# A change to a kernel

A Trainium2 kernel in raw Bass. Each change is traced through the code before it is run; then its result is given, and at the end why.

## The inputs

The reference program's inputs, by name, type and shape:

~~~text
x: float32 [50000, 128]
src: int32 [25000]
dst: int32 [25000]
edge_attr_32: float32 [25000, 32]
node_vec: float32 [50000]
L0_gnn_mW1: float32 [290, 128]
L0_gnn_mb1: float32 [128]
L0_gnn_mW2: float32 [128, 128]
L0_gnn_mb2: float32 [128]
L0_gnn_uW1: float32 [257, 128]
L0_gnn_ub1: float32 [128]
L0_gnn_uW2: float32 [128, 128]
L0_gnn_ub2: float32 [128]
L0_gnn_ln_gamma: float32 [128]
L0_gnn_ln_beta: float32 [128]
~~~

## The kernel

This version passes the check below. Parts that the changes do not touch are left out, as marked.

~~~python
from contextlib import ExitStack
import concourse.bass as bass
from concourse import mybir
P = 128
H = 128
EDGE_DIM = 32
NODES = 50000
EDGES = 25000
EPS = 1e-5
E_TILES = 4
E_STEP = E_TILES * P
EDGE_STEPS = -(-EDGES // E_STEP)
EDGES_PAD = EDGE_STEPS * E_STEP
N_TILES = 8
N_STEP = N_TILES * P
NODE_STEPS = -(-NODES // N_STEP)
NODES_PAD = NODE_STEPS * N_STEP
DUMMY = NODES_PAD
TABLE_ROWS = NODES_PAD + P
ROW = 1 + H
FEAT = 1 + EDGE_DIM + 1
SRC_ROW = 1 + EDGE_DIM + ROW
RING = 4
NEAR = 1024
SCATTER_LAG = 5
NODE_LAG = 7
ZERO_ROWS = 2048
ZERO_DMAS = NODES_PAD // ZERO_ROWS
CLEAR_ITS = 6
ZERO_REACH = 7
N_PARTS = 9 * N_TILES
PART_GROUPS = 1 + -(-NODE_STEPS // N_TILES)
ZERO_FIRST = 5
assert ZERO_REACH * N_STEP + NEAR <= ZERO_FIRST * ZERO_ROWS
MAGIC = 0x5F3759DF
NEWTON = 3
C_IDENT, C_LOWER, C_DUMMY, C_PLACE = 0, P, 2 * P, 2 * P + 1
EDGE_COLS = EDGES_PAD // P
C_COLS = C_PLACE + EDGE_COLS
WHOLE, EDGES_ONLY, NODES_ONLY = "whole", "edges", "nodes"
def wait(eng, semaphore, count):
    if isinstance(count, int) and count <= 0:
        return
    eng.wait_ge(semaphore, count)
def wait_apart(eng, semaphore, count, passed):
    if isinstance(count, int) and count <= 0:
        return
    eng.wait_ge(semaphore, count)
    eng.sem_inc(passed, 1)
class Step:
    def __init__(self, n, phase, quarter):
        self.n = n
        self.slot = phase % RING
        self.fills4 = quarter + phase // RING
        self.half = phase % 2
        self.fills2 = 2 * quarter + phase // 2
class Iteration:
    def __init__(self, mode, phase, quarter):
        self.mode = mode
        self.phase, self.quarter = phase, quarter
        self.n = RING * quarter + phase
        self.edges, self.nodes = mode != NODES_ONLY, mode != EDGES_ONLY
        self.lag = NODE_LAG if mode == WHOLE else 2
    def _step(self, shift, steps, present):
        n = self.n + shift
        if not present or (isinstance(n, int) and not 0 <= n < steps):
            return None
        return Step(n, self.phase + shift, self.quarter)
    def edge(self, shift):
        return self._step(shift, EDGE_STEPS, self.edges)
    def node(self, shift):
        return self._step(shift - self.lag, NODE_STEPS, self.nodes)
    def edges_upto(self, shift):
        if not self.edges:
            return EDGE_STEPS
        n = self.n + shift + 1
        return min(max(n, 0), EDGE_STEPS) if isinstance(n, int) else n
    def nodes_upto(self, shift):
        if not self.nodes:
            return 0
        n = self.n - self.lag + shift + 1
        return min(max(n, 0), NODE_STEPS) if isinstance(n, int) else n
    def stats_before(self):
        return self.n + (EDGE_STEPS if self.mode == NODES_ONLY else 0)
PIPELINES = {WHOLE: (NODE_LAG + 6, EDGE_STEPS - 2, NODE_STEPS + NODE_LAG + 4),
             EDGES_ONLY: (SCATTER_LAG + 4, EDGE_STEPS - 2, EDGE_STEPS + SCATTER_LAG),
             NODES_ONLY: (8, NODE_STEPS - 2, NODE_STEPS + 6)}
def run_pipeline(eng, mode, body):
    first, last, total = PIPELINES[mode]
    first = -(-first // RING)
    last = last // RING
    for n in range(first * RING):
        body(Iteration(mode, n % RING, n // RING))
    with eng.Fori(first, last) as quarter:
        for phase in range(RING):
            body(Iteration(mode, phase, quarter))
    for n in range(last * RING, total):
        body(Iteration(mode, n % RING, n // RING))
def gnn_layer(nc, rows, ends, dst_place, attr, node_vec, mW1, mb1, mW2, mb2, uW1, ub1, uW2, ub2,
              gamma, beta, consts, out):
    f32, bf16, i32 = mybir.dt.float32, mybir.dt.bfloat16, mybir.dt.int32
    ALU, ACT, AX = mybir.AluOpType, mybir.ActivationFunctionType, mybir.AxisListType
# ... lines 103 to 107 left out
    table = nc.dram_tensor("table", (TABLE_ROWS, H), f32, kind="Internal").ap()
    table_v = table[0:NODES_PAD, :].rearrange("(s p j) f -> s p (j f)", p=P, j=N_TILES)
    ctx = ExitStack()
    with ctx:
        def sb(name, shape, dt=f32):
            return ctx.enter_context(nc.sbuf_tensor(name, shape, dt))
        def pb(name, shape, dt=f32):
            return ctx.enter_context(nc.psum_tensor(name, shape, dt))
        def sem(name):
            return ctx.enter_context(nc.semaphore(name))
        const = sb("const_sb", [P, C_COLS])
        ident, lower = const[:, C_IDENT:C_IDENT + P], const[:, C_LOWER:C_LOWER + P]
        dummy_row, place = const[:, C_DUMMY:C_DUMMY + 1], const[:, C_PLACE:C_PLACE + EDGE_COLS]
        ident_b = sb("ident_b", [P, P], bf16)
        w_src, w_dst, w_feat = sb("w_src", [P, H]), sb("w_dst", [P, H]), sb("w_feat", [FEAT, H])
        w_node, w_agg, w_msg, w_msg_t = sb("w_node", [P, H]), sb("w_agg", [P, H]), sb("w_msg", [P, H]), sb("w_msg_t", [P, H])
        w_fold, w_out = sb("w_fold", [P, H]), sb("w_out", [P, H])
        mb1_col, ub1_col, mb2_col, w_coord_col = (sb(n, [P, 1]) for n in ("mb1_col", "ub1_col", "mb2_col", "w_coord_col"))
        gamma_b, beta_b = sb("gamma_b", [P, 1, H]), sb("beta_b", [P, 1, H])
        bias_rest = sb("bias_rest", [1, 2, 3, H])
        bias_part = sb("bias_part", [1, 2, 3, H], bf16)
        bias_rows = sb("bias_rows", [96, 2, H], bf16)
        ones_rows = sb("ones_rows", [96, P], bf16)
        coord = sb("coord", [P, NODE_STEPS, N_TILES])
        coord_rest = sb("coord_rest", [P, NODE_STEPS, N_TILES])
# ... lines 133 to 145 left out
        dst_in = [sb(f"dst_in{b}", [P, E_TILES, ROW]) for b in range(RING)]
        ends_norm = [sb(f"ends_norm{b}", [P, 2 * E_TILES, H]) for b in range(2)]
        ends_t, feat_t = sb("ends_t", [P, 2 * E_STEP]), sb("feat_t", [FEAT, E_STEP])
        hidden_e, msg, sums = sb("hidden_e", [P, E_STEP]), sb("msg", [P, E_STEP]), [sb(f"sums{b}", [P, E_TILES, H]) for b in range(RING)]
        equal = [sb(f"equal{b}", [P, E_TILES, P]) for b in range(RING)]
        upto, own_off = sb("upto", [P, E_TILES]), sb("own_off", [P, E_TILES])
        row_off = sb("row_off", [P, E_TILES])
        table_row = [sb(f"table_row{b}", [P, E_TILES], i32) for b in range(RING)]
        x_in = [sb(f"x_in{b}", [P, N_TILES, ROW]) for b in range(RING)]
        agg_in = [sb(f"agg_in{b}", [P, N_TILES, H]) for b in range(2)]
        x_norm = [sb(f"x_norm{b}", [P, N_TILES, H]) for b in range(2)]
        x_beta = [sb(f"x_beta{b}", [P, N_TILES, H]) for b in range(RING)]
        h_t, hidden_n = sb("h_t", [P, N_STEP]), sb("hidden_n", [P, N_STEP])
        y_norm = [sb(f"y_norm{b}", [P, N_TILES, H]) for b in range(2)]
        scaled = sb("scaled", [P, N_TILES, H])
        y_out = [sb(f"y_out{b}", [P, N_TILES, H]) for b in range(2)]
        NS = 3 * N_TILES
        stats = sb("stats", [P, NS, 6])
        s_add, s_sub, s_m2, s_m2s, s_sq, var = (
            sb(n, [P, NS]) for n in ("s_add", "s_sub", "s_m2", "s_m2s", "s_sq", "var"))
        guess = sb("guess", [P, NS], i32)
        root = [sb(f"root{n}", [P, NS]) for n in range(NEWTON)]
        root_a, root_b = sb("root_a", [P, NS]), sb("root_b", [P, NS])
        mean = [sb(f"mean{b}", [P, NS]) for b in range(RING)]
        rstd = [sb(f"rstd{b}", [P, NS]) for b in range(RING)]
        minus = [sb(f"minus{b}", [P, NS]) for b in range(RING)]
        ps_t = pb("ps_t", [P, N_STEP])
        ps_hid = pb("ps_hid", [P, N_STEP])
        ps_upd = pb("ps_upd", [P, N_STEP])
        ps_e = pb("ps_e", [P, E_STEP])
        ps_f = pb("ps_f", [P, E_STEP])
        sp_passed, pool_passed = sem("sp_passed"), sem("pool_passed")
        consts_loaded, weights_loaded = sem("consts_loaded"), sem("weights_loaded")
# ... lines 179 to 190 left out
        ends_transposed, ends_copied = sem("ends_transposed"), sem("ends_copied")
        hidden_e_summed, hidden_e_ready = sem("hidden_e_summed"), sem("hidden_e_ready")
        msg_summed, msg_ready = sem("msg_summed"), sem("msg_ready")
        equal_ready, rows_ready, row_ops = sem("equal_ready"), sem("rows_ready"), sem("row_ops")
        sums_summed, sums_ready = sem("sums_summed"), sem("sums_ready")
        scattered = sem("scattered")
        x_beta_ready, x_norm_ready = sem("x_beta_ready"), sem("x_norm_ready")
        x_transposed, x_copied = sem("x_transposed"), sem("x_copied")
        hidden_n_summed, hidden_n_ready = sem("hidden_n_summed"), sem("hidden_n_ready")
        update_summed, y_norm_ready = sem("update_summed"), sem("y_norm_ready")
# ... lines 201 to 203 left out
        def near_flag(eng):
            eng.wait_ge(near_known, 1)
            return eng.value_load(near[0:1, 0:1], min_val=0, max_val=1)
        N_WEIGHTS = 16
        @block.sync
        def _(sp):
# ... lines 210 to 227 left out
            def load_edges(s):
                b = s.slot
                wait_apart(sp, gathered[b], s.fills4 * 32 * E_TILES, sp_passed)
                wait_apart(sp, rows_ready, s.n - RING + 1, sp_passed)
                wait_apart(sp, ends_transposed, s.n - RING + 1, sp_passed)
                sp.dma_start(end_idx[b][:, :, :].rearrange("p t c -> p (t c)"), ends_v[s.n]).then_inc(edge_loaded[b], 16)
                sp.dma_start(dst_row[b][:, :], dst_v[bass.ds(s.n, 1), :].broadcast_to([P, E_STEP])).then_inc(edge_loaded[b], 16)
                sp.dma_start(src_in[b][:, :, 1:1 + EDGE_DIM], attr_v[s.n]).then_inc(edge_loaded[b], 16)
            def load_nodes(k):
                b = k.slot
                wait_apart(sp, x_norm_ready, k.n - RING + 1, sp_passed)
                wait_apart(sp, x_beta_ready, k.n - RING + 1, sp_passed)
                sp.dma_start(x_in[b][:, :, :].rearrange("p j f -> p (j f)"), rows_v[k.n]).then_inc(x_loaded[b], 16)
            def body(it):
                if isinstance(it.n, int) and it.n == 0:
                    for s in (it.edge(0), it.edge(1)):
                        if s:
                            load_edges(s)
                if s := it.edge(2):
                    load_edges(s)
                if isinstance(it.n, int) and it.n == 0:
                    for k in (it.node(0), it.node(1)):
                        if k:
                            load_nodes(k)
                if k := it.node(2):
                    load_nodes(k)
                if k := it.node(0):
                    b = k.half
                    reach = k.n + 2 if it.mode == WHOLE else EDGE_STEPS
                    wait_apart(sp, scattered, 16 * E_TILES * (min(reach, EDGE_STEPS) if isinstance(reach, int) else reach), sp_passed)
                    wait_apart(sp, hidden_n_summed, k.n - 1, sp_passed)
                    sp.dma_start(agg_in[b][:, :, :].rearrange("p j f -> p (j f)"), table_v[k.n]).then_inc(agg_loaded[b], 16)
                if k := it.node(-4):
                    b = k.half
                    wait_apart(sp, out_ready, k.n + 1, sp_passed)
                    sp.dma_start(out_v[k.n], y_out[b][:, :, :].rearrange("p j f -> p (j f)")).then_inc(stored[b], 16)
# ... lines 264 to 272 left out
        def _(pool):
            nc.gpsimd.memset(zeros[:, :], 0.0).then_inc(zeros_made, 1)
            def gather(s, t, side, dst):
                nc.gpsimd.indirect_dma_start(
                    out=dst, out_offset=None, in_=rows,
                    in_offset=bass.IndirectOffsetOnAxis(ap=end_idx[s.slot][:, t, side:side + 1], axis=0),
                ).then_inc(gathered[s.slot], 16)
            def body(it):
                new, old = it.edge(0), it.edge(-SCATTER_LAG)
                if new:
                    wait_apart(pool, edge_loaded[new.slot], (new.fills4 + 1) * 48, pool_passed)
                    wait_apart(pool, ends_norm_ready, new.n - RING + 1, pool_passed)
                    wait_apart(pool, ends_transposed, new.n - RING + 1, pool_passed)
                for t in range(E_TILES):
                    if new:
                        gather(new, t, 0, src_in[new.slot][:, t, 1 + EDGE_DIM:SRC_ROW])
                        gather(new, t, 1, dst_in[new.slot][:, t, :])
                    if old:
                        if t == 0:
                            wait_apart(pool, sums_ready, old.n + 1, pool_passed)
                            wait_apart(pool, rows_ready, old.n + 1, pool_passed)
                            if isinstance(old.n, int) and old.n == 0:
                                pool.wait_ge(zero_first, 16 * (ZERO_FIRST + 1))
                            if isinstance(old.n, int) and old.n == (ZERO_REACH if it.mode == WHOLE else 0):
                                pool.wait_ge(zero_rest, 16 * (ZERO_DMAS - ZERO_FIRST))
                        wait_apart(pool, scattered, 16 * (E_TILES * old.n + t), pool_passed)
                        nc.gpsimd.indirect_dma_start(
                            out=table, out_offset=bass.IndirectOffsetOnAxis(ap=table_row[old.slot][:, t:t + 1], axis=0),
                            in_=sums[old.slot][:, t, :], in_offset=None, compute_op=ALU.add,
                        ).then_inc(scattered, 16)
            flag = near_flag(pool)
            with pool.If(flag > 0):
                run_pipeline(pool, WHOLE, body)
            with pool.Else():
                run_pipeline(pool, EDGES_ONLY, body)
            pool.wait_ge(scattered, 16 * E_TILES * EDGE_STEPS)
        @block.tensor
        def _(pe):
            def cols(t):
                return slice(t * P, (t + 1) * P)
            pe.wait_ge(consts_loaded, 32)
            pe.wait_ge(off_most_ready, 1)
            nc.tensor.transpose(ps_f[0:1, 0:P], off_most[:, :], ident).then_inc(off_row_ready, 1)
            pe.wait_ge(weights_loaded, 16 * N_WEIGHTS)
            nc.tensor.transpose(ps_e[:, 0:P], w_msg[:, :], ident).then_inc(weights_multiplied, 1)
            pe.wait_ge(weights_copied, 1)
            nc.tensor.matmul(ps_hid[:, 0:P], w_msg_t[:, :], w_agg[:, :], start=True, stop=True)
            nc.tensor.matmul(ps_upd[0:1, 0:P], mb2_col[:, :], w_agg[:, :], start=True, stop=True).then_inc(weights_multiplied, 1)
            pe.wait_ge(parts_ready, 1)
            for g in range(PART_GROUPS):
                if g >= 2:
                    pe.wait_ge(parts_copied, g - 1)
                bank = (ps_t[0:N_PARTS, 0:E_STEP] if g % 2 == 0 else ps_t[0:N_PARTS, E_STEP:N_STEP]).bitcast(bf16)
                for j in range(N_TILES):
                    if g == 0:
                        last = nc.tensor.transpose(bank[:, cols(j)], wc_cols[:, j, :, :, :].rearrange("p j a w -> p (j a w)"), ident_b[:, :])
                    elif (k := (g - 1) * N_TILES + j) < NODE_STEPS:
                        last = nc.tensor.transpose(bank[:, cols(j)], coord_part[:, k, :, :, :].rearrange("p j a w -> p (j a w)"), ident_b[:, :])
                last.then_inc(parts_transposed, 1)
            pe.wait_ge(parts_copied, PART_GROUPS)
            pe.wait_ge(setup_ready, 1)
            pe.wait_ge(bias_spread, 1)
            def body(it):
                k, e, old = it.node(0), it.edge(-2), it.edge(-3)
                if k:
                    pe.wait_ge(x_norm_ready, k.n + 1)
                    wait(pe, x_copied, k.n)
                    wait(pe, ends_copied, it.edges_upto(-3))
                    for j in range(N_TILES):
                        last = nc.tensor.transpose(ps_t[:, cols(j)], x_norm[k.half][:, j, :], ident)
                    last.then_inc(x_transposed, 1)
                if old:
                    pe.wait_ge(hidden_e_ready, old.n + 1)
                    for t in range(E_TILES):
                        nc.tensor.matmul(ps_e[:, cols(t)], ones_rows[:, :], bias_rows[:, 0, :], start=True, stop=False)
                        last = nc.tensor.matmul(ps_e[:, cols(t)], hidden_e[:, cols(t)], w_fold[:, :], start=False, stop=True)
                    last.then_inc(msg_summed, 1)
                if e:
                    pe.wait_ge(ends_norm_ready, e.n + 1)
                    wait(pe, ends_copied, e.n)
                    wait(pe, x_copied, it.nodes_upto(0))
                    for t in range(2 * E_TILES):
                        nc.tensor.transpose(ps_t[:, cols(t)], ends_norm[e.half][:, t, :], ident)
                    pe.wait_ge(edge_loaded[e.slot], (e.fills4 + 1) * 48)
                    pe.wait_ge(gathered[e.slot], (e.fills4 + 1) * 32 * E_TILES)
                    pe.wait_ge(feat_joined, e.n + 1)
                    wait(pe, sums_ready, e.n - 1)
                    for t in range(E_TILES):
                        last = nc.tensor.transpose(ps_f[:, cols(t)], src_in[e.slot][:, t, 0:P], ident)
                    last.then_inc(ends_transposed, 1)
                if k:
                    pe.wait_ge(x_copied, k.n + 1)
                    wait(pe, hidden_n_ready, k.n)
                    pe.wait_ge(agg_loaded[k.half], 16 * (k.fills2 + 1))
                    for j in range(N_TILES):
                        if j % E_TILES == 0:
                            bank = slice(j * P, j * P + E_STEP)
                            nc.tensor.matmul(ps_hid[:, bank], w_node[:, :], h_t[:, bank], start=True, stop=False)
                        nc.tensor.matmul(ps_hid[:, cols(j)], wc_rows[:, j, :], coord_t[:, k.n, :], start=False, stop=False)
                        last = nc.tensor.matmul(ps_hid[:, cols(j)], agg_in[k.half][:, j, :], ident, is_transpose=True,
                                                start=False, stop=j % E_TILES == E_TILES - 1)
                    last.then_inc(hidden_n_summed, 1)
                if e:
                    pe.wait_ge(ends_copied, e.n + 1)
                    wait(pe, msg_ready, e.n)
                    nc.tensor.matmul(ps_e[:, :], w_src[:, :], ends_t[:, 0:E_STEP], start=True, stop=False)
                    nc.tensor.matmul(ps_e[:, :], w_dst[:, :], ends_t[:, E_STEP:], start=False, stop=False)
                    nc.tensor.matmul(ps_e[:, :], w_feat[:, :], feat_t[:, :], start=False, stop=True).then_inc(hidden_e_summed, 1)
                if old:
                    pe.wait_ge(msg_ready, old.n + 1)
                    pe.wait_ge(equal_ready, old.n + 1)
                    wait(pe, ends_copied, it.edges_upto(-2))
                    for t in range(E_TILES):
                        last = nc.tensor.matmul(ps_f[:, cols(t)], equal[old.slot][:, t, :], msg[:, cols(t)], start=True, stop=True)
                    last.then_inc(sums_summed, 1)
                if k:
                    pe.wait_ge(hidden_n_ready, k.n + 1)
                    wait(pe, y_norm_ready, k.n)
                    for j in range(N_TILES):
                        nc.tensor.matmul(ps_upd[:, cols(j)], ones_rows[:, :], bias_rows[:, 1, :], start=True, stop=False)
                        nc.tensor.matmul(ps_upd[:, cols(j)], hidden_n[:, cols(j)], w_out[:, :], start=False, stop=False)
                        last = nc.tensor.matmul(ps_upd[:, cols(j)], h_t[:, cols(j)], ident, is_transpose=True, start=False, stop=True)
                    last.then_inc(update_summed, 1)
            flag = near_flag(pe)
            with pe.If(flag > 0):
                run_pipeline(pe, WHOLE, body)
            with pe.Else():
                run_pipeline(pe, EDGES_ONLY, body)
                run_pipeline(pe, NODES_ONLY, body)
        @block.scalar
        def _(act):
            act.wait_ge(weights_multiplied, 1)
            nc.scalar.activation(w_msg_t[:, :], ps_e[:, 0:P], ACT.Copy).then_inc(weights_copied, 1)
            act.wait_ge(weights_multiplied, 2)
            nc.scalar.activation(w_fold[:, :], ps_hid[:, 0:P], ACT.Copy)
            nc.scalar.activation(bias_rest[0:1, 0, 0, :], ps_upd[0:1, 0:P], ACT.Copy).then_inc(weights_copied, 1)
            for g in range(PART_GROUPS):
                act.wait_ge(parts_transposed, g + 1)
                bank = (ps_t[0:N_PARTS, 0:E_STEP] if g % 2 == 0 else ps_t[0:N_PARTS, E_STEP:N_STEP]).bitcast(bf16)
                if g == 0:
                    dst, n = wc_rows[:, :, :], N_TILES
                else:
                    n = min(N_TILES, NODE_STEPS - (g - 1) * N_TILES)
                    dst = coord_t[:, (g - 1) * N_TILES:(g - 1) * N_TILES + n, :]
                nc.scalar.activation(dst.rearrange("q j p -> q (j p)"), bank[:, 0:n * P], ACT.Copy).then_inc(parts_copied, 1)
            act.wait_ge(setup_ready, 1)
            for w in range(3):
                last = nc.scalar.activation(bias_rows[32 * w:32 * w + 1, :, :], bias_part[0:1, :, w, :], ACT.Copy)
            last.then_inc(bias_spread, 1)
            def clear(first, rows_each, done):
                act.dma_start(table[first:first + P * rows_each, :].rearrange("(p r) f -> p (r f)", p=P),
                              zeros[:, 0:rows_each * H]).then_inc(done, 16)
            def body(it):
                if it.edges and isinstance(it.n, int) and it.n < CLEAR_ITS:
                    if it.n == 0:
                        act.wait_ge(zeros_made, 1)
                        tail = ZERO_DMAS * ZERO_ROWS
                        clear(tail, (TABLE_ROWS - tail) // P, zero_first)
                    for z in range(it.n * ZERO_DMAS // CLEAR_ITS, (it.n + 1) * ZERO_DMAS // CLEAR_ITS):
                        clear(z * ZERO_ROWS, ZERO_ROWS // P, zero_first if z < ZERO_FIRST else zero_rest)
                k, e, old, new, nxt, prev = it.node(0), it.edge(-2), it.edge(-3), it.edge(-1), it.node(1), it.node(-1)
                def norm_edges(tiles):
                    for c in tiles:
                        t = c % E_TILES
                        source = src_in[new.slot][:, t, FEAT:] if c < E_TILES else dst_in[new.slot][:, t, 1:]
                        last = nc.scalar.activation(ends_norm[new.half][:, c, :], source, ACT.Identity,
                                                    bias=minus[was][:, c:c + 1], scale=rstd[was][:, c:c + 1])
                    return last
                def norm_nodes(tiles):
                    for j in tiles:
                        c = 2 * E_TILES + j
                        last = nc.scalar.activation(x_norm[nxt.half][:, j, :], x_in[nxt.slot][:, j, 1:], ACT.Identity,
                                                    bias=minus[was][:, c:c + 1], scale=rstd[was][:, c:c + 1])
                    return last
                now, was = it.phase, (it.phase - 1) % RING
                if k:
                    act.wait_ge(x_transposed, k.n + 1)
                    wait(act, update_summed, k.n)
                    nc.scalar.activation(h_t[:, :], ps_t[:, :], ACT.Relu).then_inc(x_copied, 1)
                if new:
                    act.wait_ge(rstd_ready, it.stats_before())
                    act.wait_ge(gathered[new.slot], (new.fills4 + 1) * 32 * E_TILES)
                    wait(act, ends_transposed, new.n - 1)
                    norm_edges(range(E_TILES))
                if old:
                    act.wait_ge(msg_summed, old.n + 1)
                    wait(act, sums_summed, old.n)
                    nc.scalar.activation(msg[:, :], ps_e[:, :], ACT.Copy).then_inc(msg_ready, 1)
                if e:
                    act.wait_ge(ends_transposed, e.n + 1)
                    wait(act, hidden_e_summed, e.n)
                    nc.scalar.activation(ends_t[:, :], ps_t[:, :], ACT.Relu)
                    nc.scalar.activation(feat_t[:, :], ps_f[0:FEAT, :], ACT.Copy).then_inc(ends_copied, 1)
                if new:
                    norm_edges(range(E_TILES, 2 * E_TILES)).then_inc(ends_norm_ready, 1)
                if k:
                    act.wait_ge(hidden_n_summed, k.n + 1)
                    wait(act, update_summed, k.n)
                    nc.scalar.activation(hidden_n[:, :], ps_hid[:, :], ACT.Silu, bias=ub1_col[:, :]).then_inc(hidden_n_ready, 1)
                if nxt:
                    act.wait_ge(rstd_ready, it.stats_before())
                    act.wait_ge(x_loaded[nxt.slot], 16 * (nxt.fills4 + 1))
                    wait(act, x_transposed, nxt.n - 1)
                    norm_nodes(range(N_TILES // 2))
                if e:
                    act.wait_ge(hidden_e_summed, e.n + 1)
                    wait(act, msg_summed, e.n)
                    nc.scalar.activation(hidden_e[:, :], ps_e[:, :], ACT.Silu, bias=mb1_col[:, :]).then_inc(hidden_e_ready, 1)
                if old:
                    act.wait_ge(sums_summed, old.n + 1)
                    wait(act, scattered, 16 * E_TILES * (old.n - RING + 1))
                    nc.scalar.activation(sums[old.slot][:, :, :].rearrange("p t f -> p (t f)"), ps_f[:, :], ACT.Copy).then_inc(sums_ready, 1)
                if nxt:
                    norm_nodes(range(N_TILES // 2, N_TILES)).then_inc(x_norm_ready, 1)
                if prev:
                    act.wait_ge(rstd_ready, it.stats_before() + 1)
                    act.wait_ge(update_summed, prev.n + 1)
                    wait(act, scaled_ready, prev.n - 1)
                    for j in range(N_TILES):
                        c = 2 * E_TILES + N_TILES + j
                        last = nc.scalar.activation(y_norm[prev.half][:, j, :], ps_upd[:, j * P:(j + 1) * P], ACT.Identity,
                                                    bias=minus[now][:, c:c + 1], scale=rstd[now][:, c:c + 1])
                    last.then_inc(y_norm_ready, 1)
            flag = near_flag(act)
            with act.If(flag > 0):
                run_pipeline(act, WHOLE, body)
            with act.Else():
                run_pipeline(act, EDGES_ONLY, body)
                run_pipeline(act, NODES_ONLY, body)
        STAT_OPS = 15
        @block.vector
        def _(dve):
            V = nc.vector
            dve.wait_ge(consts_loaded, 32)
            V.tensor_tensor(off_place[:, :], dst_all[:, :], place, ALU.subtract).then_inc(setup_ops, 1)
# ... lines 508 to 510 left out
            V.tensor_reduce(off_most[:, :], off_square[:, :], AX.X, ALU.max).then_inc(off_most_ready, 1)
            V.tensor_copy(ident_b[:, :], ident)
            V.memset(bias_rows[:, :, :], 0.0)
            V.memset(ones_rows[:, :], 1.0)
            V.memset(wc_cols[:, :, :, :, :], 0.0).then_inc(setup_ops, 1)
            dve.wait_ge(off_row_ready, 1)
            V.tensor_reduce(off_max[:, :], ps_f[0:1, 0:P], AX.X, ALU.max).then_inc(setup_ops, 1)
            dve.wait_ge(setup_ops, 4)
            V.tensor_scalar(near[:, :], off_max[:, :], float(NEAR) ** 2, None, ALU.is_le).then_inc(near_known, 1)
            dve.wait_ge(weights_loaded, 16 * N_WEIGHTS)
            done = 4
            for part in range(3):
                c_from, w_from = (coord, w_coord_col[:, :]) if part == 0 else (coord_rest, wc_rest[:, part - 1:part])
                V.tensor_copy(wc_part[:, part:part + 1], w_from)
                V.tensor_copy(coord_part[:, :, :, part, :],
                              c_from[:, :, :].rearrange("p s (j o) -> p (s j) o", o=1).broadcast_to([P, NODE_STEPS * N_TILES, 3])
                              .rearrange("p (s j) w -> p s j w", j=N_TILES)).then_inc(setup_ops, 1)
                done += 1
                dve.wait_ge(setup_ops, done)
                if part < 2:
                    V.tensor_tensor(wc_rest[:, part:part + 1], w_from, wc_part[:, part:part + 1], ALU.subtract)
                    V.tensor_tensor(coord_rest[:, :, :], c_from[:, :, :], coord_part[:, :, :, part, 0], ALU.subtract).then_inc(setup_ops, 1)
                    done += 1
                    dve.wait_ge(setup_ops, done)
            for j in range(N_TILES):
                last = V.tensor_copy(wc_cols[:, j, j, :, :], wc_part[:, :].rearrange("p (o w) -> p o w", o=1).broadcast_to([P, 3, 3]))
            last.then_inc(parts_ready, 1)
            dve.wait_ge(weights_copied, 2)
            for part in range(3):
                V.tensor_copy(bias_part[:, :, part, :], bias_rest[:, :, part, :]).then_inc(setup_ops if part < 2 else setup_ready, 1)
                if part < 2:
                    done += 1
                    dve.wait_ge(setup_ops, done)
                    V.tensor_tensor(bias_rest[:, :, part + 1, :], bias_rest[:, :, part, :], bias_part[:, :, part, :],
                                    ALU.subtract).then_inc(setup_ops, 1)
                    done += 1
                    dve.wait_ge(setup_ops, done)
            def body(it):
                new, nxt, prev = it.edge(0), it.node(2), it.node(-1)
                own, done = it.edge(-1), it.node(-2)
                b = it.phase
                HALF = N_TILES // 2
                def beside(n):
                    if own and n < E_TILES:
                        if n == 0:
                            dve.wait_ge(edge_loaded[own.slot], (own.fills4 + 1) * 48)
                            wait(dve, sums_summed, own.n - RING + 1)
                        last = V.scalar_tensor_tensor(
                            equal[own.slot][:, n, :], dst_row[own.slot][:, :].rearrange("p (j t) -> p t j", t=E_TILES)[:, n, :],
                            end_idx[own.slot][:, n, 1:2], lower, ALU.is_equal, ALU.mult, accum_out=upto[:, n:n + 1])
                        if n == E_TILES - 1:
                            last.then_inc(equal_ready, 1)
                            V.tensor_scalar(own_off[:, :], end_idx[own.slot][:, :, 1], dummy_row, None, ALU.subtract).then_inc(row_ops, 1)
                    if own and n == E_TILES + 1:
                        dve.wait_ge(row_ops, 2 * own.n + 1)
                        V.scalar_tensor_tensor(row_off[:, :], upto[:, :], 1.5, own_off[:, :], ALU.is_lt, ALU.mult).then_inc(row_ops, 1)
                    if own and n == E_TILES + 3:
                        dve.wait_ge(row_ops, 2 * own.n + 2)
                        wait(dve, scattered, 16 * E_TILES * (own.n - RING + 1))
                        V.tensor_scalar(table_row[own.slot][:, :], row_off[:, :], dummy_row, None, ALU.add).then_inc(rows_ready, 1)
                    if done and n in (4, 6):
                        part = slice(0, HALF) if n == 4 else slice(HALF, N_TILES)
                        dve.wait_ge(y_norm_ready, done.n + 1)
                        last = V.tensor_tensor(scaled[:, part, :], y_norm[done.half][:, part, :],
                                               gamma_b[:, :, :].broadcast_to([P, HALF, H]), ALU.mult)
                        if n == 6:
                            last.then_inc(scaled_ready, 1)
                    if done and n in (8, 9):
                        part = slice(0, HALF) if n == 8 else slice(HALF, N_TILES)
                        dve.wait_ge(scaled_ready, done.n + 1)
                        dve.wait_ge(x_beta_ready, done.n + 1)
                        wait(dve, stored[done.half], 16 * done.fills2)
                        last = V.tensor_tensor(y_out[done.half][:, part, :], scaled[:, part, :], x_beta[done.slot][:, part, :], ALU.add)
                        if n == 9:
                            last.then_inc(out_ready, 1)
                    if nxt and n in (10, 11):
                        part = slice(0, HALF) if n == 10 else slice(HALF, N_TILES)
                        wait(dve, out_ready, nxt.n - RING + 1)
                        last = V.tensor_tensor(x_beta[nxt.slot][:, part, :], x_in[nxt.slot][:, part, 1:],
                                               beta_b[:, :, :].broadcast_to([P, HALF, H]), ALU.add)
                        if n == 11:
                            last.then_inc(x_beta_ready, 1)
                if not (new or nxt or prev):
                    for n in range(12):
                        beside(n)
                    return
                base = it.stats_before() * STAT_OPS
                lo = 0 if new else 2 * E_TILES if nxt else 2 * E_TILES + N_TILES
                hi = 2 * E_TILES + 2 * N_TILES if prev else 2 * E_TILES + N_TILES if nxt else 2 * E_TILES
                at = slice(lo, hi)
                if new:
                    dve.wait_ge(gathered[new.slot], (new.fills4 + 1) * 32 * E_TILES)
                    V.tensor_copy(src_in[new.slot][:, :, 0:1], dst_in[new.slot][:, :, 0:1]).then_inc(feat_joined, 1)
                    for t in range(E_TILES):
                        V.bn_stats(stats[:, t, :], src_in[new.slot][:, t, FEAT:])
                        last = V.bn_stats(stats[:, E_TILES + t, :], dst_in[new.slot][:, t, 1:])
                if nxt:
                    dve.wait_ge(x_loaded[nxt.slot], 16 * (nxt.fills4 + 1))
                    for j in range(N_TILES):
                        last = V.bn_stats(stats[:, 2 * E_TILES + j, :], x_in[nxt.slot][:, j, 1:])
                if prev:
                    dve.wait_ge(update_summed, prev.n + 1)
                    for j in range(N_TILES):
                        last = V.bn_stats(stats[:, 2 * E_TILES + N_TILES + j, :], ps_upd[:, j * P:(j + 1) * P])
                last.then_inc(stat_ops, 1)
                beside(0)
                dve.wait_ge(stat_ops, base + 1)
                V.tensor_tensor(s_add[:, at], stats[:, at, 1], stats[:, at, 4], ALU.add)
                V.tensor_tensor(s_sub[:, at], stats[:, at, 1], stats[:, at, 4], ALU.subtract)
                V.tensor_tensor(s_m2[:, at], stats[:, at, 2], stats[:, at, 5], ALU.add).then_inc(stat_ops, 1)
                beside(1)
                dve.wait_ge(stat_ops, base + 2)
                wait(dve, ends_norm_ready, it.edges_upto(-RING))
                wait(dve, x_norm_ready, it.nodes_upto(-2))
                V.scalar_tensor_tensor(s_sq[:, at], s_sub[:, at], 0.25, s_sub[:, at], ALU.mult, ALU.mult)
                V.tensor_scalar(mean[b][:, at], s_add[:, at], 0.5, None, ALU.mult)
                V.tensor_scalar(s_m2s[:, at], s_m2[:, at], 1.0 / H, EPS, ALU.mult, ALU.add).then_inc(stat_ops, 1)
                beside(2)
                dve.wait_ge(stat_ops, base + 3)
                V.tensor_tensor(var[:, at], s_m2s[:, at], s_sq[:, at], ALU.add).then_inc(stat_ops, 1)
                beside(3)
                dve.wait_ge(stat_ops, base + 4)
                V.tensor_scalar(guess[:, at], var[:, at].bitcast(i32), 1, None, ALU.logical_shift_right).then_inc(stat_ops, 1)
                beside(4)
                dve.wait_ge(stat_ops, base + 5)
                V.tensor_scalar(root[0][:, at].bitcast(i32), guess[:, at], -1, MAGIC, ALU.mult, ALU.add).then_inc(stat_ops, 1)
                op = 6
                for n in range(NEWTON):
                    result = root[n + 1] if n < NEWTON - 1 else rstd[b]
                    beside(5 + 2 * n)
                    dve.wait_ge(stat_ops, base + op)
                    V.tensor_tensor(root_a[:, at], root[n][:, at], root[n][:, at], ALU.mult).then_inc(stat_ops, 1)
                    beside(6 + 2 * n)
                    dve.wait_ge(stat_ops, base + op + 1)
                    V.scalar_tensor_tensor(root_b[:, at], root_a[:, at], -0.5, var[:, at], ALU.mult, ALU.mult).then_inc(stat_ops, 1)
# ... lines 646 to 658 left out
def kernel(x, src, dst, edge_attr_32, node_vec, L0_gnn_mW1, L0_gnn_mb1, L0_gnn_mW2, L0_gnn_mb2, L0_gnn_uW1,
# ... lines 660 to 687 left out
    args = [nc.dram_tensor(n, a.shape, mybir.dt.from_np(a.dtype), kind="ExternalInput").ap() for n, a in arrays.items()]
    out = nc.dram_tensor("out", (NODES_PAD, H), mybir.dt.float32, kind="ExternalOutput").ap()
# ... lines 690 to 693 left out
~~~

## The check

Each version is built for the chip and then run in the instruction-level simulator with its race detector on. The run must end, and the outputs must be finite and agree with the reference within bounds. A version can fail by a data race, a semaphore race, a deadlock, NaN or inf, wrong values, a read of memory that it has not written, or a refusal by the build. The simulator fills memory that was never written with NaN and refuses most reads of bytes that still belong to an earlier tile.

## Change 1, to the kernel above

~~~diff
--- before.py
+++ after.py
@@ -155,7 +155,8 @@
         agg_in = [sb(f"agg_in{b}", [P, N_TILES, H]) for b in range(2)]
         x_norm = [sb(f"x_norm{b}", [P, N_TILES, H]) for b in range(2)]
         x_beta = [sb(f"x_beta{b}", [P, N_TILES, H]) for b in range(RING)]
-        h_t, hidden_n = sb("h_t", [P, N_STEP]), sb("hidden_n", [P, N_STEP])
+        h_t = [sb(f"h_t{b}", [P, N_STEP]) for b in range(2)]
+        hidden_n = sb("hidden_n", [P, N_STEP])
         y_norm = [sb(f"y_norm{b}", [P, N_TILES, H]) for b in range(2)]
         scaled = sb("scaled", [P, N_TILES, H])
         y_out = [sb(f"y_out{b}", [P, N_TILES, H]) for b in range(2)]
@@ -333,7 +334,7 @@
             pe.wait_ge(setup_ready, 1)
             pe.wait_ge(bias_spread, 1)
             def body(it):
-                k, e, old = it.node(0), it.edge(-2), it.edge(-3)
+                k, prev, e, old = it.node(0), it.node(-1), it.edge(-2), it.edge(-3)
                 if k:
                     pe.wait_ge(x_norm_ready, k.n + 1)
                     wait(pe, x_copied, k.n)
@@ -341,6 +342,16 @@
                     for j in range(N_TILES):
                         last = nc.tensor.transpose(ps_t[:, cols(j)], x_norm[k.half][:, j, :], ident)
                     last.then_inc(x_transposed, 1)
+                if prev:
+                    pe.wait_ge(hidden_n_ready, prev.n + 1)
+                    for j in range(N_TILES):
+                        if j % E_TILES == 0:
+                            wait(pe, y_norm_ready, 2 * prev.n - 1 + j // E_TILES)
+                        nc.tensor.matmul(ps_upd[:, cols(j)], ones_rows[:, :], bias_rows[:, 1, :], start=True, stop=False)
+                        nc.tensor.matmul(ps_upd[:, cols(j)], hidden_n[:, cols(j)], w_out[:, :], start=False, stop=False)
+                        last = nc.tensor.matmul(ps_upd[:, cols(j)], h_t[prev.half][:, cols(j)], ident, is_transpose=True, start=False, stop=True)
+                        if j % E_TILES == E_TILES - 1:
+                            last.then_inc(update_summed, 1)
                 if old:
                     pe.wait_ge(hidden_e_ready, old.n + 1)
                     for t in range(E_TILES):
@@ -367,7 +378,7 @@
                     for j in range(N_TILES):
                         if j % E_TILES == 0:
                             bank = slice(j * P, j * P + E_STEP)
-                            nc.tensor.matmul(ps_hid[:, bank], w_node[:, :], h_t[:, bank], start=True, stop=False)
+                            nc.tensor.matmul(ps_hid[:, bank], w_node[:, :], h_t[k.half][:, bank], start=True, stop=False)
                         nc.tensor.matmul(ps_hid[:, cols(j)], wc_rows[:, j, :], coord_t[:, k.n, :], start=False, stop=False)
                         last = nc.tensor.matmul(ps_hid[:, cols(j)], agg_in[k.half][:, j, :], ident, is_transpose=True,
                                                 start=False, stop=j % E_TILES == E_TILES - 1)
@@ -385,14 +396,6 @@
                     for t in range(E_TILES):
                         last = nc.tensor.matmul(ps_f[:, cols(t)], equal[old.slot][:, t, :], msg[:, cols(t)], start=True, stop=True)
                     last.then_inc(sums_summed, 1)
-                if k:
-                    pe.wait_ge(hidden_n_ready, k.n + 1)
-                    wait(pe, y_norm_ready, k.n)
-                    for j in range(N_TILES):
-                        nc.tensor.matmul(ps_upd[:, cols(j)], ones_rows[:, :], bias_rows[:, 1, :], start=True, stop=False)
-                        nc.tensor.matmul(ps_upd[:, cols(j)], hidden_n[:, cols(j)], w_out[:, :], start=False, stop=False)
-                        last = nc.tensor.matmul(ps_upd[:, cols(j)], h_t[:, cols(j)], ident, is_transpose=True, start=False, stop=True)
-                    last.then_inc(update_summed, 1)
             flag = near_flag(pe)
             with pe.If(flag > 0):
                 run_pipeline(pe, WHOLE, body)
@@ -447,8 +450,8 @@
                 now, was = it.phase, (it.phase - 1) % RING
                 if k:
                     act.wait_ge(x_transposed, k.n + 1)
-                    wait(act, update_summed, k.n)
-                    nc.scalar.activation(h_t[:, :], ps_t[:, :], ACT.Relu).then_inc(x_copied, 1)
+                    wait(act, update_summed, 2 * k.n - 2)
+                    nc.scalar.activation(h_t[k.half][:, :], ps_t[:, :], ACT.Relu).then_inc(x_copied, 1)
                 if new:
                     act.wait_ge(rstd_ready, it.stats_before())
                     act.wait_ge(gathered[new.slot], (new.fills4 + 1) * 32 * E_TILES)
@@ -465,34 +468,35 @@
                     nc.scalar.activation(feat_t[:, :], ps_f[0:FEAT, :], ACT.Copy).then_inc(ends_copied, 1)
                 if new:
                     norm_edges(range(E_TILES, 2 * E_TILES)).then_inc(ends_norm_ready, 1)
-                if k:
-                    act.wait_ge(hidden_n_summed, k.n + 1)
-                    wait(act, update_summed, k.n)
-                    nc.scalar.activation(hidden_n[:, :], ps_hid[:, :], ACT.Silu, bias=ub1_col[:, :]).then_inc(hidden_n_ready, 1)
                 if nxt:
                     act.wait_ge(rstd_ready, it.stats_before())
                     act.wait_ge(x_loaded[nxt.slot], 16 * (nxt.fills4 + 1))
                     wait(act, x_transposed, nxt.n - 1)
                     norm_nodes(range(N_TILES // 2))
-                if e:
-                    act.wait_ge(hidden_e_summed, e.n + 1)
-                    wait(act, msg_summed, e.n)
-                    nc.scalar.activation(hidden_e[:, :], ps_e[:, :], ACT.Silu, bias=mb1_col[:, :]).then_inc(hidden_e_ready, 1)
-                if old:
-                    act.wait_ge(sums_summed, old.n + 1)
-                    wait(act, scattered, 16 * E_TILES * (old.n - RING + 1))
-                    nc.scalar.activation(sums[old.slot][:, :, :].rearrange("p t f -> p (t f)"), ps_f[:, :], ACT.Copy).then_inc(sums_ready, 1)
-                if nxt:
-                    norm_nodes(range(N_TILES // 2, N_TILES)).then_inc(x_norm_ready, 1)
+                if k:
+                    act.wait_ge(hidden_n_summed, k.n + 1)
+                    wait(act, update_summed, 2 * k.n)
+                    nc.scalar.activation(hidden_n[:, :], ps_hid[:, :], ACT.Silu, bias=ub1_col[:, :]).then_inc(hidden_n_ready, 1)
                 if prev:
                     act.wait_ge(rstd_ready, it.stats_before() + 1)
-                    act.wait_ge(update_summed, prev.n + 1)
+                    act.wait_ge(update_summed, 2 * prev.n + 2)
                     wait(act, scaled_ready, prev.n - 1)
                     for j in range(N_TILES):
                         c = 2 * E_TILES + N_TILES + j
                         last = nc.scalar.activation(y_norm[prev.half][:, j, :], ps_upd[:, j * P:(j + 1) * P], ACT.Identity,
                                                     bias=minus[now][:, c:c + 1], scale=rstd[now][:, c:c + 1])
-                    last.then_inc(y_norm_ready, 1)
+                        if j % E_TILES == E_TILES - 1:
+                            last.then_inc(y_norm_ready, 1)
+                if e:
+                    act.wait_ge(hidden_e_summed, e.n + 1)
+                    wait(act, msg_summed, e.n)
+                    nc.scalar.activation(hidden_e[:, :], ps_e[:, :], ACT.Silu, bias=mb1_col[:, :]).then_inc(hidden_e_ready, 1)
+                if nxt:
+                    norm_nodes(range(N_TILES // 2, N_TILES)).then_inc(x_norm_ready, 1)
+                if old:
+                    act.wait_ge(sums_summed, old.n + 1)
+                    wait(act, scattered, 16 * E_TILES * (old.n - RING + 1))
+                    nc.scalar.activation(sums[old.slot][:, :, :].rearrange("p t f -> p (t f)"), ps_f[:, :], ACT.Copy).then_inc(sums_ready, 1)
             flag = near_flag(act)
             with act.If(flag > 0):
                 run_pipeline(act, WHOLE, body)
@@ -568,30 +572,30 @@
                         dve.wait_ge(row_ops, 2 * own.n + 2)
                         wait(dve, scattered, 16 * E_TILES * (own.n - RING + 1))
                         V.tensor_scalar(table_row[own.slot][:, :], row_off[:, :], dummy_row, None, ALU.add).then_inc(rows_ready, 1)
-                    if done and n in (4, 6):
-                        part = slice(0, HALF) if n == 4 else slice(HALF, N_TILES)
-                        dve.wait_ge(y_norm_ready, done.n + 1)
+                    if done and n in (12, 13):
+                        part = slice(0, HALF) if n == 12 else slice(HALF, N_TILES)
+                        dve.wait_ge(y_norm_ready, 2 * done.n + 2)
                         last = V.tensor_tensor(scaled[:, part, :], y_norm[done.half][:, part, :],
                                                gamma_b[:, :, :].broadcast_to([P, HALF, H]), ALU.mult)
-                        if n == 6:
+                        if n == 13:
                             last.then_inc(scaled_ready, 1)
-                    if done and n in (8, 9):
-                        part = slice(0, HALF) if n == 8 else slice(HALF, N_TILES)
+                    if done and n in (14, 15):
+                        part = slice(0, HALF) if n == 14 else slice(HALF, N_TILES)
                         dve.wait_ge(scaled_ready, done.n + 1)
                         dve.wait_ge(x_beta_ready, done.n + 1)
                         wait(dve, stored[done.half], 16 * done.fills2)
                         last = V.tensor_tensor(y_out[done.half][:, part, :], scaled[:, part, :], x_beta[done.slot][:, part, :], ALU.add)
-                        if n == 9:
+                        if n == 15:
                             last.then_inc(out_ready, 1)
-                    if nxt and n in (10, 11):
-                        part = slice(0, HALF) if n == 10 else slice(HALF, N_TILES)
+                    if nxt and n in (16, 17):
+                        part = slice(0, HALF) if n == 16 else slice(HALF, N_TILES)
                         wait(dve, out_ready, nxt.n - RING + 1)
                         last = V.tensor_tensor(x_beta[nxt.slot][:, part, :], x_in[nxt.slot][:, part, 1:],
                                                beta_b[:, :, :].broadcast_to([P, HALF, H]), ALU.add)
-                        if n == 11:
+                        if n == 17:
                             last.then_inc(x_beta_ready, 1)
                 if not (new or nxt or prev):
-                    for n in range(12):
+                    for n in (12, 13, 14, 15, 16, 17, *range(12)):
                         beside(n)
                     return
                 base = it.stats_before() * STAT_OPS
@@ -608,9 +612,12 @@
                     dve.wait_ge(x_loaded[nxt.slot], 16 * (nxt.fills4 + 1))
                     for j in range(N_TILES):
                         last = V.bn_stats(stats[:, 2 * E_TILES + j, :], x_in[nxt.slot][:, j, 1:])
+                for n in (12, 13, 14, 15, 16, 17):
+                    beside(n)
                 if prev:
-                    dve.wait_ge(update_summed, prev.n + 1)
                     for j in range(N_TILES):
+                        if j % E_TILES == 0:
+                            dve.wait_ge(update_summed, 2 * prev.n + 1 + j // E_TILES)
                         last = V.bn_stats(stats[:, 2 * E_TILES + N_TILES + j, :], ps_upd[:, j * P:(j + 1) * P])
                 last.then_inc(stat_ops, 1)
                 beside(0)
~~~

### Trace

1. Hunks in order.
 - Buffers: `h_t` becomes two `[P, N_STEP]` buffers indexed by `half`; `hidden_n` stays single.
 - PE: the update matmuls into `ps_upd` move from the end of step k's iteration to the next one, as `prev`, after the x transposes. `update_summed` rises once per half, so twice per step.
 - PE: the `ps_hid` matmul reads `h_t[k.half]`; the old update block goes.
 - ACT: the `h_t` write waits `2 * k.n - 2`. `hidden_n` moves after the first half of `norm_nodes`. `y_norm` moves before `hidden_e`, with two `y_norm_ready` increments per step. The `sums` copy becomes last.
 - DVE: the node parts of `beside` are renumbered 12 to 17 and run before the `prev` statistics, which wait per half.

2. Space. `h_t` grows by 1024 * 4 = 4096 bytes per partition. Some allocations are left out, so no total forms; the growth is small. PSUM is unchanged: 2+2+2+1+1 banks, eight in all. Each half of `ps_upd` is exactly one 2 KiB bank.

3. Counters. `update_summed` reaches 2p+1 after half 0 of step p and 2p+2 after half 1. `y_norm_ready` does the same. Each has one incrementing engine, and the Trainium skill states that matmuls complete in program order and that ScalarE is strict FIFO, so values are unambiguous. Printed users: PE `2 * prev.n - 1 + j // E_TILES`, ACT `2 * k.n - 2`, `2 * k.n` and `2 * prev.n + 2`, DVE `2 * done.n + 2` and `2 * prev.n + 1 + j // E_TILES`. No printed user keeps the old scale. Part of the DVE body is left out, so the verdict rests on the printed users.

4. First trips, WHOLE, lag 7. At n=7, k=0: ACT's h_t wait is -2, skipped; `hidden_n` waits 0, skipped. At n=8, prev=0: PE waits `hidden_n_ready` 1, and its `y_norm_ready` counts are -1 and 0, skipped. DVE waits 1 then 2; ACT waits 2. At n=9, prev=1: PE waits `y_norm_ready` 1 for bank 0 and 2 for bank 1, both made by ACT at n=8. Unrolling ends at n=16, where k=9 and prev=8, so all symbolic counts are positive. Last: k=48 at n=55, and its update runs at n=56 of 60. In NODES_ONLY, k=48 is at n=50 and prev=48 at n=51 of 55. No step is lost.

5. Can `h_t[k.half]` be overwritten while still read? Its earlier reader is step k-2, both in `ps_hid` and in the update. The update of k-2 ends at 2(k-2)+2 = 2k-2, exactly ACT's wait; the `ps_hid` matmul came earlier on PE. The update of k-1 may run meanwhile, on the other half. For the first read, `pe.wait_ge(x_copied, k.n + 1)` comes before H(k), and U(k) follows `hidden_n_ready`. Parity: `half` is (phase+shift) % 2, and 4*quarter is even, so it follows n.

6. Single `hidden_n`: U(k-1) reads it in iteration k. ACT writes step k after `wait(act, update_summed, 2 * k.n)`, which is both halves of U(k-1). Closed by that line.

7. Banks of `ps_upd`. U(p) half 0 starts at `y_norm_ready` 2p-1: ACT has finished bank 0 of step p-1, though it may still read bank 1. That is another bank, which the Trainium skill's PSUM page permits. DVE's bn_stats of p-1 had read both banks before `rstd_ready`, on which ACT waited before either half of `y_norm`. DVE reads bank 0 of p at 2p+1 while PE writes bank 1. Does `start=True` at a later column group spoil an earlier one in the bank? It clears written-bits, not data, and each three-matmul group finishes before the next begins.

8. Can the reordered engines wait in a circle? Take a middle iteration n with k=n-7. PE: T(k) needs x_norm k from ACT n-1; U(k-1) needs `hidden_n` k-1 and `y_norm` k-2, both from ACT n-1. The msg matmul needs `hidden_e` from ACT n-1. The edge transposes need `x_copied` k, which is ACT's first act in n, needing only T(k) and U(k-2); `sums_ready` n-3 means step n-4, made at the end of ACT n-1. H(k) then needs `agg_in`.
 ACT: `hidden_n` k needs H(k), which asks nothing later from ACT. `y_norm` k-1 needs DVE n. Then `hidden_e` and `sums` follow PE's remaining matmuls, whose `ends_copied` and `msg_ready` were incremented before `y_norm`.

9. DVE n now waits for `stored[done.half]` before the prev statistics. That store, k-4, is behind SP's `load_edges(n+2)`, which waits `ends_transposed` n-1, PE's transposes of this same iteration. Does that PE point need DVE n? By step 8 it needs ACT n-1 and the first act of ACT n; its `feat_joined` count n-1 was made by DVE n-2. SP's `agg_in` load before the store needs `scattered` through step n-6, Pool's iteration n-1. The store itself needs `out_ready` k-3, incremented by DVE n-2. DVE's later `beside(7)` needs scatter of step n-5, whose sums ACT made in n-2. No edge returns to DVE n, so no circle.

10. Renumbered parts. Parts 12 and 13 wait `y_norm_ready` 2(k-2)+2, made in ACT n-1. Part 14 waits `scaled_ready` from 13, so the same-engine read-after-write has a semaphore. Part 16 waits `out_ready` nxt.n-3 = k-1, the count that part 15 has just made, so `x_beta[nxt.slot]` (last used by step k-2) is free. `x_in` is loaded by the `x_loaded` wait above. Reuse of `y_norm[half]` is held by `wait(act, scaled_ready, prev.n - 1)`, which is scaled of p-2. `scaled` is rewritten only an iteration later, past many DVE waits. Any remaining `beside(8..11)` call now does nothing, and edge parts keep 0 to 7. The early-return list covers 12 to 17 and 0 to 11.

11. `last.then_inc(stat_ops, 1)` now follows the `beside` calls. Does it attach to one of their instructions? `last` inside `beside` is local to that function, so the outer one remains a bn_stats. Where prev is absent (n=5 to 7), the increment goes to the last x bn_stats, with x_beta adds issued after it. It still covers every bn_stats by FIFO order, so `base + 1` keeps its meaning and STAT_OPS stays right. The ring of `rstd` and `minus` is rewritten four iterations later, after part 12 has waited for a more recent `y_norm`.

12. Moved ACT blocks. The second half of `norm_nodes` still follows its `x_transposed` wait. `sums` last: `ps_f` is next written by the edge transposes at n+1, which wait `sums_ready` n-2, this copy. `ps_e` keeps its `msg_ready` and `hidden_e_ready` order. Operands are unchanged in type and memory.

13. No fault was found. The riskiest access is PE writing one bank of `ps_upd` while ACT or DVE is at the other, closed by `wait(pe, y_norm_ready, 2 * prev.n - 1 + j // E_TILES)`. The late `then_inc` and the unprinted DVE lines leave a little doubt. The forecast is a pass.

Verdict before the run: it passes the check (chance of passing: 89 in 100).

### Result

The version passed the check.

## Why change 1 passed

A near version deadlocked:

~~~text
DeadlockException: Deadlock detected!
simulate(): machine quiescent with 15 timeline(s) still parked — deadlock:
  Core 0: DVE waits for an instruction of its own.
  The program has branches, so an instruction said to be still to come may never run.
  Core 0: DVE is stuck at I-11638 (TensorTensor, kernel.py:593): out_ready (Sem157) is 0 and must be >= 1. DVE I-11696 (TensorTensor, kernel.py:587) would ad
~~~

From that version to this one:

~~~diff
--- before.py
+++ after.py
@@ -580,21 +580,21 @@
                         if n == 13:
                             last.then_inc(scaled_ready, 1)
-                    if done and n in (8, 9):
-                        part = slice(0, HALF) if n == 8 else slice(HALF, N_TILES)
+                    if done and n in (14, 15):
+                        part = slice(0, HALF) if n == 14 else slice(HALF, N_TILES)
                         dve.wait_ge(scaled_ready, done.n + 1)
                         dve.wait_ge(x_beta_ready, done.n + 1)
                         wait(dve, stored[done.half], 16 * done.fills2)
                         last = V.tensor_tensor(y_out[done.half][:, part, :], scaled[:, part, :], x_beta[done.slot][:, part, :], ALU.add)
-                        if n == 9:
+                        if n == 15:
                             last.then_inc(out_ready, 1)
-                    if nxt and n in (14, 15):
-                        part = slice(0, HALF) if n == 14 else slice(HALF, N_TILES)
+                    if nxt and n in (16, 17):
+                        part = slice(0, HALF) if n == 16 else slice(HALF, N_TILES)
                         wait(dve, out_ready, nxt.n - RING + 1)
                         last = V.tensor_tensor(x_beta[nxt.slot][:, part, :], x_in[nxt.slot][:, part, 1:],
                                                beta_b[:, :, :].broadcast_to([P, HALF, H]), ALU.add)
-                        if n == 15:
+                        if n == 17:
                             last.then_inc(x_beta_ready, 1)
                 if not (new or nxt or prev):
-                    for n in (12, 13, 14, 15, *range(12)):
+                    for n in (12, 13, 14, 15, 16, 17, *range(12)):
                         beside(n)
                     return
@@ -613,5 +613,5 @@
                     for j in range(N_TILES):
                         last = V.bn_stats(stats[:, 2 * E_TILES + j, :], x_in[nxt.slot][:, j, 1:])
-                for n in (12, 13, 14, 15):
+                for n in (12, 13, 14, 15, 16, 17):
                     beside(n)
                 if prev:
~~~

The easiest break was on DVE, where `wait(dve, out_ready, nxt.n - RING + 1)` in the x_beta add waits on a count that DVE itself raises. With `nxt = it.node(2)` and `done = it.node(-2)`, at node step k the wait asks for k+2-3 = k-1. The increment of `done` = k-2 brings `out_ready` to exactly k-1, in the same iteration. The y_out add must therefore be issued before the x_beta add. Here it is: parts 14 and 15 write y_out, parts 16 and 17 write x_beta. The kernel before the change had the same order, with 8, 9 before 10, 11.

The near version left y_out at 8, 9 but moved x_beta to the early 14, 15. The first positive count is at nxt.n = 4: it needs `out_ready` >= 1, while `done` = 0 is issued later in that iteration. The message matches: "DVE waits for an instruction of its own", I-11638 stuck with `out_ready` 0, and I-11696, a later one, would add. The rule comes from the code and the message; the Trainium skill adds that the VectorE queue is strict FIFO, so the blocked add holds back the later one.

The trace in hindsight. The forecast was right. Step 10 decided it: part 16 needs `out_ready` k-1, "the count that part 15 has just made". That is the very order the near version broke. Step 9 closed another new early wait, on `stored[done.half]`, by following SP, Pool and PE back to earlier iterations; its counts hold on recount. Step 13 named the `ps_upd` bank overlap as the riskiest access rather than the DVE order; the near run points to the latter. Step 3 rested on the printed users alone, with some DVE lines left out. The pass settles that doubt and the one about the late `then_inc` for the simulator only; behaviour on a chip is not run.

To carry over. When work is moved earlier within one engine's in-order stream, check each moved wait whose semaphore that same engine raises: compute the count it needs and confirm that the raising instruction is still issued before it.
